# A change to a kernel

A Trainium2 kernel in raw Bass. Each change is traced through the code before it is run; then its result is given, and at the end why.

## The reference

~~~python
import numpy as np
import jax
import jax.numpy as jnp
def _softmax(x, axis=-1):
    return jax.nn.softmax(x, axis=axis)
def _gelu(x):
    return jax.nn.gelu(x, approximate=True)
def _silu(x):
    return jax.nn.silu(x)
def _sigmoid(x):
    return jax.nn.sigmoid(x)
def _layernorm(x, axis=-1, eps=1e-05):
    m = jnp.mean(x, axis=axis, keepdims=True)
    v = jnp.var(x, axis=axis, keepdims=True)
    return (x - m) / jnp.sqrt(v + eps)
def _scatter_add(tgt, idx, src, axis=0):
    return tgt.at[idx].add(src)
def _segment_sum(src, seg, n):
    return jax.ops.segment_sum(src, seg, n)
kernel_name = 'mk_gnn_resnorm_d2_gnn_r32_5a5948'
def setup_inputs(seed: int=0):
    np.random.seed(seed)
    _w = jnp.asarray
    def _rec_inputs():
        import jax
        import jax.numpy as jnp
        _gk = jax.random.key(seed)
        x = -0.0009044 + 1 * jax.random.normal(jax.random.fold_in(_gk, 1), (3125, 32), jnp.float32)
        _s = jax.random.randint(jax.random.fold_in(_gk, 2), (50000,), 0, 3125, jnp.int32)
        _d = jax.random.randint(jax.random.fold_in(_gk, 3), (50000,), 0, 3125, jnp.int32)
        _loop = jnp.arange(3125, dtype=jnp.int32)
        src = jnp.concatenate([_s, _d, _loop])
        dst = jnp.concatenate([_d, _s, _loop])
        _o = jnp.argsort(dst, stable=True)
        src = src[_o]
        dst = dst[_o]
        edge_attr_16 = 0.000254156 + 0.999948 * jax.random.normal(jax.random.fold_in(_gk, 12), (103125, 16), jnp.float32)
        return (x, src, dst, edge_attr_16)
    x, src, dst, edge_attr_16 = _rec_inputs()
    def _L0_gnn_setup():
        import jax, jax.numpy as jnp
        import numpy as np
        N_NODES = 50000
        N_EDGES = 25000
        NODE_D, EDGE_D = (32, 16)
        FLOW_IN, FLOW_H, FLOW_OUT = (2 * NODE_D + EDGE_D, 64, 64)
        NODE_H, NODE_OUT = (64, 32)
        def _mlp(h, W1, b1, W2, b2):
            h = jax.nn.relu(h @ W1 + b1)
            return h @ W2 + b2
        key = jax.random.key(seed)
        ks = jax.random.split(key, 8)
        return {'x': jax.random.normal(ks[0], (N_NODES, NODE_D), dtype=jnp.float32), 'edge_index': jax.random.randint(ks[1], (2, N_EDGES), 0, N_NODES, dtype=jnp.int64), 'edge_attr': jax.random.normal(ks[2], (N_EDGES, EDGE_D), dtype=jnp.float32), 'Wf1': jax.random.normal(ks[3], (FLOW_IN, FLOW_H), dtype=jnp.float32) * (1.0 / np.sqrt(FLOW_IN)), 'bf1': jnp.zeros((FLOW_H,), dtype=jnp.float32), 'Wf2': jax.random.normal(ks[4], (FLOW_H, FLOW_OUT), dtype=jnp.float32) * (1.0 / np.sqrt(FLOW_H)), 'bf2': jnp.zeros((FLOW_OUT,), dtype=jnp.float32), 'Wn1': jax.random.normal(ks[5], (FLOW_OUT, NODE_H), dtype=jnp.float32) * (1.0 / np.sqrt(FLOW_OUT)), 'bn1': jnp.zeros((NODE_H,), dtype=jnp.float32), 'Wn2': jax.random.normal(ks[6], (NODE_H, NODE_OUT), dtype=jnp.float32) * (1.0 / np.sqrt(NODE_H)), 'bn2': jnp.zeros((NODE_OUT,), dtype=jnp.float32)}
    _L0_gnn_all = _L0_gnn_setup()
    _L0_gnn_in = {k: v for k, v in _L0_gnn_all.items() if k in ('Wf1', 'bf1', 'Wf2', 'bf2', 'Wn1', 'bn1', 'Wn2', 'bn2')}
    del _L0_gnn_all
    def _L1_gnn_setup():
        import jax, jax.numpy as jnp
        import numpy as np
        N = 3125
        E = 50000
        F_IN = 32
        F_OUT = 32
        key = jax.random.key(seed)
        k1, k2, k3, k4, k5 = jax.random.split(key, 5)
        x = jax.random.normal(k1, (N, F_IN), dtype=jnp.float32)
        edge_src = jax.random.randint(k2, (E,), 0, N, dtype=jnp.int32)
        edge_dst = jax.random.randint(k3, (E,), 0, N, dtype=jnp.int32)
        bound = 1.0 / np.sqrt(2 * F_IN)
        W = jax.random.uniform(k4, (2 * F_IN, F_OUT), minval=-bound, maxval=bound, dtype=jnp.float32)
        b = jax.random.uniform(k5, (F_OUT,), minval=-bound, maxval=bound, dtype=jnp.float32)
        return {'x': x, 'W': W, 'b': b, 'edge_src': edge_src, 'edge_dst': edge_dst}
    _L1_gnn_all = _L1_gnn_setup()
    _L1_gnn_in = {k: v for k, v in _L1_gnn_all.items() if k in ('W', 'b')}
    del _L1_gnn_all
    return {'x': x, 'src': src, 'dst': dst, 'edge_attr_16': edge_attr_16, 'L0_gnn_Wf1': _L0_gnn_in['Wf1'], 'L0_gnn_bf1': _L0_gnn_in['bf1'], 'L0_gnn_Wf2': _L0_gnn_in['Wf2'], 'L0_gnn_bf2': _L0_gnn_in['bf2'], 'L0_gnn_Wn1': _L0_gnn_in['Wn1'], 'L0_gnn_bn1': _L0_gnn_in['bn1'], 'L0_gnn_Wn2': _L0_gnn_in['Wn2'], 'L0_gnn_bn2': _L0_gnn_in['bn2'], 'L1_gnn_W': _L1_gnn_in['W'], 'L1_gnn_b': _L1_gnn_in['b']}
def reference(x, src, dst, edge_attr_16, L0_gnn_Wf1, L0_gnn_bf1, L0_gnn_Wf2, L0_gnn_bf2, L0_gnn_Wn1, L0_gnn_bn1, L0_gnn_Wn2, L0_gnn_bn2, L1_gnn_W, L1_gnn_b):
    import jax
    import jax.numpy as jnp
    def _L0_gnn_ref(x, edge_index, edge_attr, Wf1, bf1, Wf2, bf2, Wn1, bn1, Wn2, bn2):
        import jax, jax.numpy as jnp
        import numpy as np
        N_NODES = 50000
        N_EDGES = 25000
        NODE_D, EDGE_D = (32, 16)
        FLOW_IN, FLOW_H, FLOW_OUT = (2 * NODE_D + EDGE_D, 64, 64)
        NODE_H, NODE_OUT = (64, 32)
        def _mlp(h, W1, b1, W2, b2):
            h = jax.nn.relu(h @ W1 + b1)
            return h @ W2 + b2
        past, future = (edge_index[0], edge_index[1])
        x_p = x[past]
        x_f = x[future]
        flow_fwd = jnp.concatenate([x_f, x_p, edge_attr], axis=1)
        flow_bwd = jnp.concatenate([x_p, x_f, edge_attr], axis=1)
        flow_total_in = jnp.concatenate([flow_fwd, flow_bwd], axis=0)
        flow_processed = _mlp(flow_total_in, Wf1, bf1, Wf2, bf2)
        dest = jnp.concatenate([future, past], axis=0)
        flow_total = jax.ops.segment_sum(flow_processed, dest, num_segments=x.shape[0])
        return _mlp(flow_total, Wn1, bn1, Wn2, bn2)
    def _L1_gnn_ref(x, W, b, edge_src, edge_dst):
        import jax, jax.numpy as jnp
        import numpy as np
        N = 3125
        E = 50000
        F_IN = 32
        F_OUT = 32
        n = x.shape[0]
        msgs = x[edge_src]
        summed = jax.ops.segment_sum(msgs, edge_dst, num_segments=n)
        cnt = jax.ops.segment_sum(jnp.ones_like(edge_dst, dtype=x.dtype), edge_dst, num_segments=n)
        neigh_mean = summed / jnp.maximum(cnt, 1.0)[:, None]
        h = jnp.concatenate([x, neigh_mean], axis=1)
        return jax.nn.relu(h @ W + b)
    edge_index = jnp.stack([src, dst])
    x = _layernorm(x + _L0_gnn_ref(x, edge_index, edge_attr_16, L0_gnn_Wf1, L0_gnn_bf1, L0_gnn_Wf2, L0_gnn_bf2, L0_gnn_Wn1, L0_gnn_bn1, L0_gnn_Wn2, L0_gnn_bn2), axis=-1)
    x = _layernorm(x + _L1_gnn_ref(x, L1_gnn_W, L1_gnn_b, src, dst), axis=-1)
    return x
_drawn_inputs = setup_inputs
def setup_inputs(seed=0):
    import zlib
    import numpy as np
    out = dict(_drawn_inputs(seed))
    spreads = {'L0_gnn_bf1': (0.0, 0.1),
     'L0_gnn_bf2': (0.0, 0.1),
     'L0_gnn_bn1': (0.0, 2.0),
     'L0_gnn_bn2': (0.0, 2.0)}
    factors = {}
    for name, (base, spread) in spreads.items():
        noise = np.random.default_rng([zlib.crc32(name.encode()), seed]).standard_normal(out[name].shape)
        drawn = base * np.exp(spread * noise) if base else spread * noise
        out[name] = jnp.asarray(drawn.astype(out[name].dtype))
    for name, factor in factors.items():
        out[name] = (out[name] * factor).astype(out[name].dtype)
    return out
~~~

## The kernel

This version passes the check below. Parts that the changes do not touch are left out, as marked.

~~~python
import concourse.bass as bass
from concourse import mybir
from contextlib import ExitStack
P = 128
N, F = 3125, 32
E, FE = 103125, 16
HID = 64
NB = 25
NP = NB * P
NPS = NP + P
PAD_NODE = N
TRASH = N + 1
CHUNKS = [(j, min(4, NB - j)) for j in range(0, NB, 4)]
G = 4
GS = 6
CS = G * GS
ES = CS * P
NS = -(-E // ES)
NG = NS * GS
EP = NS * ES
HW = HID + 1
SW = F + 1
# ... lines 23 to 37 stand in the diff
    u16, bf16 = mybir.dt.uint16, mybir.dt.bfloat16
    ALU, ACT, AX = mybir.AluOpType, mybir.ActivationFunctionType, mybir.AxisListType.X
    ds = bass.ds
    SRC, DST = 0, 1
    ctx = ExitStack()
    with ctx:
        def sb(name, shape, dt=fp32):
            return ctx.enter_context(nc.sbuf_tensor(name, shape, dt))
        def pb(name, shape):
            return ctx.enter_context(nc.psum_tensor(name, shape, fp32))
        def sem(name):
            return ctx.enter_context(nc.semaphore(name))
# ... lines 50 to 54 left out
        xn = sb("xn", [P, NB, F])
        xparts = sb("xparts", [P, NB, XW], bf16)
# ... lines 57 to 85 left out
        ident = sb("ident", [P, P])
# ... lines 87 to 96 left out
        xs = xs_room[0:XW, :]
# ... lines 98 to 100 left out
        flag = sb("flag", [1, 1], i32)
# ... lines 102 to 115 stand in the diff
        trash_shift = [sb(f"trash_shift{i}", [P, NS, CS]) for i in range(2)]
        base_before = sb("base_before", [P, NS + 1], i32)
        same = [sb("same_src", [P, R, G, P])[:, :, :, :], ring(R * G * 2 * HID, R, P)]
        earlier = sb("earlier", [P, G, P])
        dup = sb("dup", [P, G])
# ... lines 121 to 127 stand in the diff
        spare = [ends_bc[i][:, :, :].rearrange("p a e -> p (a e)").bitcast(fp32) for i in range(2)]
        def two(room, rows, at):
            return room[0:rows, at:at + 8 * P].rearrange("k (a n) -> k a n", a=2)
        nT, uT, fT = two(spare[0], 2 * F + 1, 0), two(spare[0], HID + 1, 8 * P), two(spare[0], HID, 16 * P)
        xT, hT = two(spare[1], F + 1, 0), two(spare[1], HW, 8 * P)
# ... lines 133 to 140 stand in the diff
        s_ends = sem("ends_in")
# ... lines 142 to 146 left out
        s_xTc = sem("xT_copied")
# ... lines 148 to 161 left out
        s_ea = [sem(f"ea_landed{r}") for r in range(R)]
# ... lines 163 to 169 stand in the diff
        s_T = sem("eaT_made")
        s_Tc = sem("eaT_copied")
# ... lines 172 to 178 left out
        s_one = sem("one_hots_made")
        s_xg = sem("features_gathered")
        s_xgc = sem("features_copied")
        s_one1 = sem("l1_one_hots_made")
        s_xg1 = sem("l1_features_gathered")
        s_xg1c = sem("l1_features_copied")
# ... lines 185 to 195 left out
        s_sqd = sem("sqrt_done")
# ... lines 197 to 203 stand in the diff
        s_sums1 = sem("l1_sums_ready")
# ... lines 205 to 210 left out
        W_DMAS = 2 * G + 2 + 1 + 1 + 2 + 2 + 2 * PARTS
# ... lines 212 to 218 stand in the diff
        @block.sync
        def _(sp):
            sp.wait_ge(s_zero, 1)
            sp.dma_start(xn[0:FULLX, :, :], x.rearrange("(p j) f -> p j f", j=NB)).then_inc(s_x, 16)
            cut0 = (NS - 1) * ES
            cut1 = cut0 + FULLE * CS
            for side, e in ((DST, dst), (SRC, src)):
# ... lines 226 to 245 left out
            def program(windows):
                if windows:
                    sp.wait_ge(s_tab, 32)
                def load_ea(n, s, g):
                    sp.wait_ge(s_T, n + 1)
                    cols = slice(g * G, (g + 1) * G)
                    if isinstance(s, int) and s == NS - 1:
                        first, rest = s * ES, min(G, RESTE - g * G)
                        sp.dma_start(ea_in[g % R][0:FULLE, :, :],
                                     ea[first:first + FULLE * CS, :].rearrange("(p c) f -> p c f", c=CS)[:, cols, :]).then_inc(s_ea[g % R], 16)
                        first += FULLE * CS + g * G
                        sp.dma_start(ea_in[g % R][FULLE:FULLE + 1, 0:rest, :],
                                     ea[first:first + rest, :].rearrange("(p c) f -> p c f", p=1)).then_inc(s_ea[g % R], 16)
# ... lines 259 to 261 left out
                def load_supertile(s):
                    if windows:
                        first = sp.value_load(base_i[0:1, ds(s, 1)], min_val=0, max_val=NP - P)
                        sp.dma_start(win_rows[:, ds(s % 2, 1), :].rearrange("p a f -> p (a f)"),
                                     row_table[DST][ds(first, P), :]).then_inc(s_win_in, 16)
                    for side in range(2):
                        sp.dma_start(ends_bc[side][:, ds(s % 2, 1), :].rearrange("p a e -> p (a e)"),
                                     bc_rows(side, s)).then_inc(s_bc[side], 16)
# ... lines 270 to 276 stand in the diff
                load_supertile(0)
# ... lines 278 to 286 left out
                again = SRC if windows else DST
                sp.wait_ge(s_n[7], NC)
                if windows:
                    sp.wait_ge(s_one, NS * NB)
                sp.dma_start(ends_bc[again][:, 0, :], bc_rows(again, 0)).then_inc(s_bc[again], 16)
                with sp.Fori(1, NS) as s:
                    if windows:
                        sp.wait_ge(s_one1, (s - 1) * NB + 1)
                    else:
                        sp.wait_ge(s_mask1, (s - 1) * GS + 1)
                    sp.dma_start(ends_bc[again][:, ds(s % 2, 1), :].rearrange("p a e -> p (a e)"), bc_rows(again, s)).then_inc(s_bc[again], 16)
                if not windows:
                    for t in range(G):
                        sp.wait_ge(s_put1[t], 16 * (1 + NG))
                        sp.dma_start(parts[:, t, :, 0:SW], nei_sum[t][0:NP, :].rearrange("(p j) f -> p j f", j=NB)).then_inc(s_parts1, 16)
# ... lines 302 to 310 left out
        def _(pool):
# ... lines 312 to 322 left out
            def program(windows):
                sides = (SRC,) if windows else (SRC, DST)
                if not windows:
                    for t in range(G):
                        pool.dma_start(nei_sum[t].rearrange("(p j) f -> p (j f)", p=P), zrow[:, 0:NPS // P * SW]).then_inc(s_put1[t], 16)
                    for t in range(G):
# ... lines 329 to 339 stand in the diff
                                .then_inc(s_got[side][o % depth][c], 16)
                def scatter(n, g):
# ... lines 342 to 346 left out
                    for j, side in enumerate(sides):
                        for c in range(G):
# ... lines 349 to 351 left out
                            pool.indirect_dma_start(
                                out=hid_sum[c], in_=sums[side][:, g % 2, c, :], in_offset=None,
                                out_offset=bass.IndirectOffsetOnAxis(ap=put_idx[side][g][:, c:c + 1], axis=0),
# ... lines 355 to 364 stand in the diff
                    if scatter:
                        scatter(s * GS + g, g)
                with pool.Fori(0, NS - 1) as s:
                    for g in range(GS):
                        step(s, g, gather, scatter)
                for g in range(GS):
                    step(NS - 1, g, gather, scatter)
# ... lines 372 to 381 stand in the diff
                            .then_inc(s_got1[o % depth][c], 16)
                def scatter1(n, g):
# ... lines 384 to 388 left out
                    for c in range(G):
                        pool.indirect_dma_start(
# ... lines 391 to 398 stand in the diff
                for g in range(GS):
                    step(NS - 1, g, gather1, None if windows else scatter1)
# ... lines 401 to 405 left out
        def _(act):
# ... lines 407 to 413 stand in the diff
                act.dma_start(Wends[0:F, (2 + k) * HID:(3 + k) * HID], Wf1[F * (1 - k):F * (2 - k), :]).then_inc(s_we, 16)
# ... lines 415 to 418 left out
            for q, (j0, nj) in enumerate(CHUNKS):
                if q + 1 < NC:
                    copy_xT(q + 1)
                if nj > 2:
                    act.wait_ge(s_rows, q + 1)
                    nc.scalar.activation(tables[:, j0 + 2:j0 + nj, :],
                                         (ps_pre[1], ps_dd[SRC][1])[q % 2][:, 0:(nj - 2) * 4 * HID]
                                         .rearrange("p (j f) -> p j f", f=4 * HID), ACT.Copy).then_inc(s_rowsa, 1)
# ... lines 427 to 429 left out
            for c in range(G):
                for k in range(2):
                    act.dma_start(Cblk[c * FE:(c + 1) * FE, c, k * HID:(k + 1) * HID], Wf1[2 * F:2 * F + FE, :]).then_inc(s_w, 16)
# ... lines 433 to 440 left out
            for side in range(2):
                for h in range(2):
                    act.wait_ge(s_endsT, 2 * side + h + 1)
                    nc.scalar.activation(ends_T[side][:, 4 * h:4 * h + 4, :],
                                         (ps_pre[0], ps_pre[1])[h][0:TC, :].rearrange("r (t p) -> r t p", t=4), ACT.Copy).then_inc(s_endsTc, 1)
            act.wait_ge(s_flag, 1)
            fast = act.value_load(flag[0:1, 0:1], min_val=0, max_val=1)
            def program(windows):
# ... lines 449 to 455 stand in the diff
                    if g in mine:
                        act.wait_ge(s_add, s * k_mine + mine.index(g) + 1)
                        before = pre_sum[:, g % 2, :]
                    else:
                        act.wait_ge(s_pre, n + 1)
                        before = ps_pre[g % 2][:, :]
                    nc.scalar.activation(
                        hid[:, g % 2, :, :].rearrange("p c (k f) -> p c k f", k=2)[:, :, :, 0:HID],
                        before.rearrange("p (c k f) -> p c k f", c=G, k=2), ACT.Relu).then_inc(s_hid, 1)
# ... lines 465 to 471 stand in the diff
                    for k, (to, scalars, others) in enumerate(jobs):
# ... lines 473 to 478 left out
                    last.then_inc(made, 1)
# ... lines 480 to 493 left out
                def copy_sums(n, g):
                    act.wait_ge(s_B, R + n + 1)
                    act.wait_ge(s_sums_free, n + 1)
                    for side in sides:
                        last = nc.scalar.activation(
                            sums[side][:, g % 2, :, :],
                            ps_dd[side][g % 2][:, 0:G * HW].rearrange("p (c f) -> p c f", c=G), ACT.Copy)
                    last.then_inc(s_sums, 1)
# ... lines 502 to 507 stand in the diff
                    more = not (isinstance(s, int) and g + 2 >= GS)
                    if windows and g == BY_PE[0] - 1:
                        copy_xs(s)
# ... lines 511 to 518 stand in the diff
                for g in range(GS):
                    step(NS - 1, g)
                for t in range(NC + 2):
                    if 1 <= t <= NC:
# ... lines 523 to 525 left out
                        nc.scalar.activation(fT[:, q % 2, 0:w], ps_dd[0][q % 2][0:HID, 0:w], ACT.Copy).then_inc(s_n[3], 1)
                    if 2 <= t:
# ... lines 528 to 530 left out
                        nc.scalar.activation(uT[0:HID, q % 2, 0:w], ps_dd[1][q % 2][0:HID, 0:w], ACT.Relu, bias=bn1s[:, 0:1]).then_inc(s_n[5], 1)
                act.wait_ge(s_sq, 1)
                nc.scalar.activation(stat[:, 2, :], stat[:, 1, :], ACT.Sqrt, bias=eps[:, 0:1], scale=1.0 / F).then_inc(s_sqd, 1)
                def masks1(n, s, g):
# ... lines 535 to 538 left out
                    else:
                        act.wait_ge(s_bc[DST], 16 * (s + 1 + NS))
                        equal([job_same(DST, s, g)], n, s_apart1, s_mask1, g % R)
                def copy_sums1(n, g):
                    act.wait_ge(s_B1, R + n + 1)
                    act.wait_ge(s_sums1_free, n + 1)
                    nc.scalar.activation(
                        sums[DST][:, g % 2, :, 0:SW],
                        ps_dd[DST][g % 2][:, 0:G * SW].rearrange("p (c f) -> p c f", c=G), ACT.Copy).then_inc(s_sums1, 1)
                def copy_xg(s):
                    act.wait_ge(s_xg1, HOT + (s + 1) * NB)
# ... lines 550 to 556 stand in the diff
                masks1(1, 0, 1)
                def step1(s, g):
                    n = s * GS + g
                    if windows and g == BY_PE[0] - 1:
# ... lines 561 to 563 left out
                    if not (isinstance(s, int) and g + 2 >= GS):
# ... lines 565 to 570 left out
                for q, (j0, nj) in enumerate(CHUNKS):
                    act.wait_ge(s_m[3], q + 1)
                    nc.scalar.activation(nT[0:2 * F, q % 2, 0:nj * P], ps_pre[q % 2][0:2 * F, 0:nj * P], ACT.Copy).then_inc(s_m[4], 1)
# ... lines 574 to 580 left out
        def _(dve):
# ... lines 582 to 606 left out
            v.tensor_scalar(ident[:, :], row_no[:, :], col_no[:, 0:1], None, ALU.is_equal).then_inc(s_const, 1)
# ... lines 608 to 632 left out
            v.tensor_scalar(flag[:, :], ps_win[0:1, 0:1], -1.0, None, ALU.is_lt).then_inc(s_flag, 1)
# ... lines 634 to 639 left out
            split(xn).then_inc(s_xp, 1)
# ... lines 641 to 648 left out
            def program(windows):
                chain[0] = before
                sides = (SRC,) if windows else (SRC, DST)
                mine, depth = plan(windows)
                k_mine = len(mine)
# ... lines 654 to 661 left out
                def rows(small):
# ... lines 663 to 681 left out
                def window_T(n, s, g):
                    if windows:
                        dve.wait_ge(s_bc[DST], 16 * (s + 1))
# ... lines 685 to 687 left out
                def add(n, s, g):
                    o = mine.index(g)
                    dve.wait_ge(s_pre, n + 1)
                    for side in sides:
                        for c in range(G):
                            dve.wait_ge(s_got[side][o % depth][c], 16 * (s * (k_mine // depth) + o // depth + 1))
# ... lines 694 to 701 left out
                def flush(s, signal, sums_of, ready, need):
                    first = dve.value_load(base_before[0:1, ds(s, 1)], min_val=0, max_val=NP - P)
                    dve.wait_ge(ready, need)
                    for whole, bank, width in sums_of:
                        last = v.tensor_tensor(whole[0:width, ds(first, P)], whole[0:width, ds(first, P)], bank[0:width, 0:P], ALU.add)
                    last.then_inc(signal, 1)
                def one_hots(s, piece, again, used, made):
# ... lines 709 to 721 stand in the diff
                        copy_idx(s, o, which, signal)
                    elif not (isinstance(s, int) and s == NS - 1):
                        copy_idx(s + 1, o - k_mine, which, signal)
                for o in range(depth):
                    copy_idx(0, o, sides, s_idx)
                window_T(0, 0, 0)
# ... lines 728 to 734 stand in the diff
                    if more:
                        window_T(n + 1, s + (g + 1) // GS, (g + 1) % GS)
                    if g in mine:
                        add(n, s, g)
                        next_idx(s, g, sides, s_idx)
                    if windows and g == 0:
                        flush(s, s_win_free, [(hid_win_sum, ps_win, HW)], s_B, R + s * GS)
# ... lines 742 to 759 left out
                for t in range(NC + 3):
                    if t < NC:
                        j0, nj = CHUNKS[t]
                        dve.wait_ge(s_n[0], t + 1)
                        v.tensor_tensor(hT[:, t % 2, 0:nj * P].rearrange("f (j p) -> f j p", j=nj),
                                        ps_pre[t % 2][0:HW, 0:nj * P].rearrange("f (j p) -> f j p", j=nj),
                                        hid_cols[:, j0:j0 + nj, :], ALU.add).then_inc(s_n[1], 1)
                    if t >= 3:
# ... lines 768 to 774 stand in the diff
                        return small.rearrange("p (j a) -> p j a", a=1).to_broadcast([P, NB, F])
# ... lines 776 to 790 left out
                def prep1(n, s, g):
# ... lines 792 to 796 left out
                    if not windows:
                        dve.wait_ge(s_mask1, n + 1)
                        dedup(DST, s, g, after).then_inc(s_prep1, 1)
                for o in range(depth):
                    copy_idx(0, o, (SRC,), s_idx1)
                prep1(0, 0, 0)
# ... lines 803 to 809 stand in the diff
                    if g + 1 < GS:
                        prep1(n + 1, s, g + 1)
                    elif not (isinstance(s, int) and s == NS - 1):
# ... lines 813 to 815 left out
                    ahead(s, g, NS, s_xg1, s_one1)
                    if g in mine:
# ... lines 818 to 825 left out
                if windows:
                    flush(NS, s_win1_free, win1_sums, s_B1, R + NG)
                    for h, (j0, nj) in enumerate(((0, 15), (15, 10))):
                        dve.wait_ge(s_m[0], h + 1)
                        v.tensor_copy(total[:, j0:j0 + nj, :],
                                      ps_pre[h][:, 0:nj * SW].rearrange("p (j f) -> p j f", j=nj)).then_inc(s_m[1], 1)
                else:
# ... lines 833 to 835 left out
                    v.tensor_tensor(total[:, :, :], parts[:, 0, :, 0:SW], parts[:, 2, :, 0:SW], ALU.add).then_inc(s_m[1], 2)
# ... lines 837 to 854 left out
        def _(pe):
            pe.wait_ge(s_const, 1)
            pe.wait_ge(s_x, 16)
# ... lines 858 to 864 stand in the diff
            for q, (j0, nj) in enumerate(CHUNKS):
                if q + 1 < NC:
                    x_T(q + 1)
                pe.wait_ge(s_xTc, q + 1)
# ... lines 869 to 871 left out
                for j in range(nj):
# ... lines 873 to 878 left out
            for side in range(2):
                pe.wait_ge(s_endsf, side + 1)
                for h in range(2):
                    if side:
                        pe.wait_ge(s_endsTc, h + 1)
                    for t in range(4):
                        first = (4 * h + t) * TC
# ... lines 886 to 888 left out
            nc.tensor.matmul(ps_win[0:1, 0:1], reach[:, 3:4], ones[:, 0:1], start=True, stop=True).then_inc(s_far, 1)
            pe.wait_ge(s_flag, 1)
            fast = pe.value_load(flag[0:1, 0:1], min_val=0, max_val=1)
            def program(windows):
# ... lines 893 to 896 left out
                def ea_T(n, s, g):
                    loads = s * (GS // R) + g // R + 1
                    if isinstance(s, int) and s == NS - 1:
                        loads += g // R + 1
                    pe.wait_ge(s_ea[g % R], 16 * loads)
                    if windows and g == 0:
# ... lines 903 to 916 stand in the diff
                        for c in range(G):
                            last = nc.tensor.matmul(ps_pre[g % 2][:, c * 2 * HID:(c + 1) * 2 * HID], in_winT[:, g % R, c, :],
                                                    win_rows[:, ds(s % 2, 1), :].rearrange("p a f -> p (a f)"),
                                                    start=False, stop=c == G - 1 and not by_pe)
                    if by_pe:
                        pe.wait_ge(s_xgc, s * len(BY_PE) + BY_PE.index(g) + 1)
                        for c in range(G):
                            e0 = (BY_PE.index(g) * G + c) * P
# ... lines 925 to 949 stand in the diff
                            pe.wait_ge(s_win_free, s + 1)
                        for c in range(G):
                            nc.tensor.matmul(ps_win[0:HW, 0:P], hid[:, g % 2, c, 0:HW], in_win[:, g % R, c, :],
                                             start=g == 0 and c == 0, stop=g == GS - 1 and c == G - 1)
                    for side in sides:
                        for c in range(G):
                            h0 = HW * (1 - side)
                            last = nc.tensor.matmul(ps_dd[side][g % 2][:, c * HW:(c + 1) * HW], same[side][:, g % R, c, :],
# ... lines 958 to 960 left out
                if windows:
                    pe.wait_ge(s_xp, 1)
                    pe.sem_inc(s_xg, HOT)
                    pe.sem_inc(s_xg1, HOT)
# ... lines 965 to 971 stand in the diff
                    if g + 1 < GS:
# ... lines 973 to 984 stand in the diff
                for s in (NS - 2, NS - 1):
# ... lines 986 to 988 left out
                for t in range(NC + 3):
                    if t < NC:
                        j0, nj = CHUNKS[t]
# ... lines 992 to 994 left out
                    if 1 <= t <= NC:
# ... lines 996 to 998 left out
                        nc.tensor.matmul(ps_dd[0][q % 2][0:HID, 0:w], Wf2b[:, :], hT[:, q % 2, 0:w], start=True, stop=True).then_inc(s_n[2], 1)
                    if 2 <= t <= NC + 1:
# ... lines 1001 to 1003 left out
                        nc.tensor.matmul(ps_dd[1][q % 2][0:HID, 0:w], Wn1s[:, :], fT[:, q % 2, 0:w], start=True, stop=True).then_inc(s_n[4], 1)
                    if t >= 3:
                        q = t - 3
                        pe.wait_ge(s_n[5], q + 1)
# ... lines 1008 to 1014 stand in the diff
# ... lines 1015 to 1017 left out
                    if g not in mine:
                        turn = BY_PE.index(g)
                        pe.wait_ge(s_xg1c, s * len(BY_PE) + turn + 1)
# ... lines 1021 to 1026 left out
                    for c in range(G):
                        pe.wait_ge(s_got1[o % depth][c], 16 * (s * (len(mine) // depth) + o // depth + 1))
                    for c in range(G):
                        if windows:
                            last = nc.tensor.matmul(ps_win[0:SW, 0:P], got1[:, o % depth, c, :], in_win[:, g % R, c, :],
                                                    start=o == 0 and c == 0, stop=g == mine[-1] and c == G - 1)
                        else:
                            last = nc.tensor.matmul(ps_dd[DST][g % 2][:, c * SW:(c + 1) * SW], same[DST][:, g % R, c, :],
                                                    got1[:, o % depth, c, :], start=True, stop=True)
                    last.then_inc(s_B1, 1)
                if windows:
# ... lines 1038 to 1049 stand in the diff
                for g in range(GS):
                    step1(NS - 1, g)
                if windows:
# ... lines 1053 to 1055 left out
                    for h, (j0, nj) in enumerate(((0, 15), (15, 10))):
# ... lines 1057 to 1062 left out
                def cat_T(q):
                    j0, nj = CHUNKS[q]
# ... lines 1065 to 1083 left out
_OUTS = [((N, F), 'float32')]
def kernel(**inputs):
# ... lines 1086 to 1100 left out
    got = tuple(r.results[0][f"out_{i}_dram"] for i in range(len(_OUTS)))
    return got[0]
~~~

## The check

Each version is built for the chip and then run in the instruction-level simulator with its race detector on. The run must end, and the outputs must be finite and agree with the reference within bounds. A version can fail by a data race, a semaphore race, a deadlock, NaN or inf, wrong values, a read of memory that it has not written, or a refusal by the build. The simulator fills memory that was never written with NaN and refuses most reads of bytes that still belong to an earlier tile.

## Change 1, to the kernel above

~~~diff
--- before.py
+++ after.py
@@ -23,15 +23,17 @@
 R = 3
 PARTS = 3
 XW = PARTS * F
-BY_PE = (4, 5)
+BY_PE = (3, 4, 5)
 WIDE = len(BY_PE) * G * P
-HOT = 12
-PIECES = {GS - 1: range(0, 7), 0: range(7, 13), 1: range(13, 19), 2: range(19, NB)}
+HOT = 8
+PIECES = {3: range(0, 5), 4: range(5, 10), 5: range(10, 15), 0: range(15, 20), 1: range(20, NB)}
+EARLY = (3, 4, 5)
 TC = 102
 EPS = 1e-5
 FULLX = N // NB
 ELAST = E - (NS - 1) * ES
 FULLE, RESTE = ELAST // CS, ELAST % CS
+assert NB % HOT == 1
 assert TRASH + P <= NPS and FULLX * NB == N and NS * CS % TC == 0
 def build(nc, x, src, dst, ea, Wf1, bf1, Wf2, bf2, Wn1, bn1, Wn2, bn2, W, b, out):
     fp32, i32, u32 = mybir.dt.float32, mybir.dt.int32, mybir.dt.uint32
@@ -102,14 +104,14 @@
         ends_bc = [sb(f"ends_bc{i}", [P, 2, ES], u16) for i in range(2)]
         ea_in = [sb(f"ea_in{r}", [P, G, FE]) for r in range(R)]
         win_rows = sb("win_rows", [P, 2, 2 * HID])
-        get_idx = [[sb(f"get_idx{i}_{r}", [P, G], u32) for r in range(4)] for i in range(2)]
+        get_idx = [[sb(f"get_idx{i}_{r}", [P, G], u32) for r in range(R)] for i in range(2)]
         put_idx = [[sb(f"put_idx{i}_{r}", [P, G], u32) for r in range(GS)] for i in range(2)]
         one_of = sb("one_of", [P, HOT, WIDE], bf16)
         no_hots = one_of[:, :, :].rearrange("p j e -> p (j e)").bitcast(fp32)
         def ring(at, depth, width):
             return no_hots[:, at:at + depth * G * width].rearrange("p (r c f) -> p r c f", r=depth, c=G)
-        got = [sb("got_src", [P, 4, G, 2 * HID])[:, :, :, :], ring(0, R, 2 * HID)]
-        got1 = sb("nei_rows", [P, 4, G, SW])
+        got = [sb("got_src", [P, R, G, 2 * HID])[:, :, :, :], ring(0, R, 2 * HID)]
+        got1 = sb("nei_rows", [P, R, G, SW])
         xg = sb("xg", [P, WIDE // P, XW + 1], bf16)
         in_win_b = sb("in_win_b", [P, len(BY_PE), G, P], bf16)
         apart = [sb(f"apart{i}", [P, G, P]) for i in range(4)]
@@ -121,7 +123,7 @@
         shift = sb("shift", [P, G])
         in_win = sb("in_win", [P, R, G, P])
         in_winT = sb("in_winT", [P, R, G, P])
-        eaT = sb("eaT", [G * FE, 2, P])
+        eaT = sb("eaT", [G * FE, R, P])
         pre_sum = sb("pre_sum", [P, 2, G * 2 * HID])
         hid = sb("hid", [P, 2, G, 2 * HW])
         sums = [sb("sums_src", [P, 2, G, HW])[:, :, :, :], ring(R * G * (2 * HID + P), 2, HW)]
@@ -133,8 +135,10 @@
         cat = zrow[:, 0:NB * 2 * F].rearrange("p (j f) -> p j f", j=NB)
         ps_pre = [pb(f"ps_pre{i}", [P, 512]) for i in range(2)]
         ps_dd = [[pb(f"ps_dd{i}_{j}", [P, 512]) for j in range(2)] for i in range(2)]
-        ps_eaT = pb("ps_eaT", [P, 512])
+        ps_more = pb("ps_more", [P, 512])
         ps_win = pb("ps_win", [P, 512])
+        ps_src = ps_dd[DST] + [ps_more]
+        EA_T = 512 - P
         s_w = sem("weights_in")
         s_we = sem("first_weights_in")
         s_x = sem("x_in")
@@ -163,7 +167,7 @@
         s_win_in = sem("win_rows_landed")
         s_bc = [sem(f"ends_bc_landed{i}") for i in range(2)]
         s_idx = sem("get_idx_ready")
-        s_got = [[[sem(f"got{i}_{r}_{c}") for c in range(G)] for r in range(4)] for i in range(2)]
+        s_got = [[[sem(f"got{i}_{r}_{c}") for c in range(G)] for r in range(R)] for i in range(2)]
         s_link = sem("prep_chain")
         s_winT = sem("window_T_ready")
         s_prep = sem("prep_ready")
@@ -197,7 +201,7 @@
         s_x1 = sem("x1_ready")
         s_x1t = sem("x1_table_written")
         s_idx1 = sem("l1_get_idx_ready")
-        s_got1 = [[sem(f"l1_got_{r}_{c}") for c in range(G)] for r in range(4)]
+        s_got1 = [[sem(f"l1_got_{r}_{c}") for c in range(G)] for r in range(R)]
         s_link1 = sem("l1_prep_chain")
         s_prep1 = sem("l1_prep_ready")
         s_B1 = sem("l1_rows_used")
@@ -212,7 +216,7 @@
         NC = len(CHUNKS)
         def plan(windows):
             mine = [g for g in range(GS) if not (windows and g in BY_PE)]
-            return mine, (4 if windows else 3)
+            return mine, R
         def bc_rows(side, s):
             return ends_list[side][ds(s * ES, ES)].rearrange("(a n) -> a n", a=1).to_broadcast([P, ES])
         block = ctx.enter_context(nc.Block())
@@ -270,7 +274,7 @@
                 def supertile(s, first=False):
                     for g in range(GS):
                         load_ea(s * GS + g, s, g)
-                        if g == 1 and not (isinstance(s, int) and s == NS - 1):
+                        if g == 3 and not (isinstance(s, int) and s == NS - 1):
                             sp.wait_ge(s_pre, s * GS + 1)
                             sp.wait_ge(s_prep, s * GS + 1)
                             load_supertile(s + 1)
@@ -329,11 +333,11 @@
                         pool.wait_ge(s_put1[t], 16)
                 mine, depth = plan(windows)
                 k_mine = len(mine)
-                def gather(m, o):
+                def gather(m, o, columns=range(G)):
                     pool.wait_ge(s_idx, m + 1)
                     pool.nop(nofuse=True)
                     for side in sides:
-                        for c in range(G):
+                        for c in columns:
                             pool.indirect_dma_start(
                                 out=got[side][:, o % depth, c, :], out_offset=None, in_=row_table[side],
                                 in_offset=bass.IndirectOffsetOnAxis(ap=get_idx[side][o % depth][:, c:c + 1], axis=0))\
@@ -355,10 +359,21 @@
                                 compute_op=ALU.add).then_inc(s_put[c], 16)
                 pool.sem_inc(s_sums_free, 1)
                 lead = depth - 1
-                for o in range(lead):
-                    gather(o, o)
+                halves = (range(0, G // 2), range(G // 2, G))
+                def first(gather):
+                    for o in range(lead):
+                        gather(o, o)
+                    if windows:
+                        gather(lead, lead, halves[0])
+                first(gather)
                 def step(s, g, gather, scatter):
-                    if g in mine:
+                    if windows:
+                        if g == 0:
+                            gather(s * k_mine + lead, lead, halves[1])
+                        elif not (isinstance(s, int) and s == NS - 1):
+                            o = (g - 1) // 2
+                            gather((s + 1) * k_mine + o, o, halves[(g - 1) % 2])
+                    elif g in mine:
                         o = mine.index(g)
                         if not (isinstance(s, int) and o + lead >= k_mine):
                             gather(s * k_mine + o + lead, (o + lead) % k_mine)
@@ -372,10 +387,10 @@
                 pool.wait_ge(s_x1t, 16)
                 if not windows:
                     pool.sem_inc(s_sums1_free, 1)
-                def gather1(m, o):
+                def gather1(m, o, columns=range(G)):
                     pool.wait_ge(s_idx1, m + 1)
                     pool.nop(nofuse=True)
-                    for c in range(G):
+                    for c in columns:
                         pool.indirect_dma_start(
                             out=got1[:, o % depth, c, 0:F], out_offset=None, in_=x1_table,
                             in_offset=bass.IndirectOffsetOnAxis(ap=get_idx[SRC][o % depth][:, c:c + 1], axis=0))\
@@ -391,8 +406,7 @@
                             out=nei_sum[c], in_=sums[DST][:, g % 2, c, 0:SW], in_offset=None,
                             out_offset=bass.IndirectOffsetOnAxis(ap=put_idx[DST][g][:, c:c + 1], axis=0),
                             compute_op=ALU.add).then_inc(s_put1[c], 16)
-                for o in range(lead):
-                    gather1(o, o)
+                first(gather1)
                 with pool.Fori(0, NS - 1) as s:
                     for g in range(GS):
                         step(s, g, gather1, None if windows else scatter1)
@@ -407,7 +421,7 @@
             def copy_xT(q):
                 act.wait_ge(s_xT, q + 1)
                 w = CHUNKS[q][1] * P
-                nc.scalar.activation(xT[0:F, q % 2, 0:w], (ps_eaT, ps_win)[q % 2][0:F, 0:w], ACT.Copy).then_inc(s_xTc, 1)
+                nc.scalar.activation(xT[0:F, q % 2, 0:w], (ps_more, ps_win)[q % 2][0:F, 0:w], ACT.Copy).then_inc(s_xTc, 1)
             both = Wf1[0:2 * F, :].rearrange("(k r) f -> r k f", k=2)
             act.dma_start(Wends[0:F, 0:2 * HID].rearrange("r (k f) -> r k f", k=2), both).then_inc(s_we, 16)
             for k in range(2):
@@ -449,7 +463,7 @@
                 sides = (SRC,) if windows else (SRC, DST)
                 def copy_eaT(n, g):
                     act.wait_ge(s_T, R + n + 1)
-                    nc.scalar.activation(eaT[:, g % 2, :], ps_eaT[0:G * FE, 0:P], ACT.Copy).then_inc(s_Tc, 1)
+                    nc.scalar.activation(eaT[:, g % R, :], ps_dd[SRC][(g + 1) % 2][0:G * FE, EA_T:512], ACT.Copy).then_inc(s_Tc, 1)
                 mine, depth = plan(windows)
                 k_mine = len(mine)
                 def relu(n, s, g):
@@ -465,7 +479,7 @@
                 def copy_xs(s):
                     act.wait_ge(s_xg, HOT + (s + 1) * NB)
                     for k in range(len(BY_PE)):
-                        nc.scalar.activation(xs[:, k * G * P:(k + 1) * G * P], ps_dd[DST][k][0:XW, :], ACT.Copy).then_inc(s_xgc, 1)
+                        nc.scalar.activation(xs[:, k * G * P:(k + 1) * G * P], ps_src[k][0:XW, :], ACT.Copy).then_inc(s_xgc, 1)
                 def col(side, s, g, c):
                     return ends_f[side][:, :].rearrange("p (s c) -> p s c", s=NS)[:, ds(s, 1), g * G + c:g * G + c + 1].rearrange("p a c -> p (a c)")
                 def equal(jobs, n, distance, made, room=0):
@@ -502,6 +516,7 @@
                 masks(0, 0, 0)
                 copy_eaT(0, 0)
                 copy_eaT(1, 1)
+                copy_eaT(2, 2)
                 masks(1, 0, 1)
                 def step(s, g):
                     n = s * GS + g
@@ -511,8 +526,9 @@
                     relu(n, s, g)
                     if more:
                         masks(n + 2, s + (g + 2) // GS, (g + 2) % GS)
-                        copy_eaT(n + 2, (g + 2) % GS)
                     copy_sums(n, g)
+                    if not (isinstance(s, int) and g + R >= GS):
+                        copy_eaT(n + R, (g + R) % GS)
                 with act.Fori(0, NS - 1) as s:
                     for g in range(GS):
                         step(s, g)
@@ -550,7 +566,7 @@
                     act.wait_ge(s_B1, R + s * GS + 1)
                     for k in range(len(BY_PE)):
                         nc.scalar.activation(xg[:, k * G:(k + 1) * G, 0:XW],
-                                             ps_dd[DST][k][:, 0:G * XW].rearrange("p (c f) -> p c f", c=G), ACT.Copy).then_inc(s_xg1c, 1)
+                                             ps_src[k][:, 0:G * XW].rearrange("p (c f) -> p c f", c=G), ACT.Copy).then_inc(s_xg1c, 1)
                 if not windows:
                     act.sem_inc(s_sums1, 2)
                 masks1(0, 0, 0)
@@ -709,13 +725,13 @@
                     if piece[0] == 0:
                         dve.wait_ge(s_bc[SRC], 16 * (s + 1 + again))
                     for j in piece:
-                        dve.wait_ge(used, s * NB + j + 1)
+                        dve.wait_ge(used, s * NB + (HOT if j == 0 else j + 1))
                         v.tensor_scalar(one_of[:, j % HOT, :],
                                         ends_bc[SRC][:, ds(s % 2, 1), BY_PE[0] * G * P:BY_PE[0] * G * P + WIDE].rearrange("p a e -> p (a e)"),
                                         node_no[:, j:j + 1], None, ALU.is_equal).then_inc(made, 1)
                 def ahead(s, g, again, used, made):
-                    if windows and g in PIECES and not (isinstance(s, int) and g == GS - 1):
-                        one_hots(s + 1 if g == GS - 1 else s, PIECES[g], again, used, made)
+                    if windows and g in PIECES and not (isinstance(s, int) and g in EARLY):
+                        one_hots(s + 1 if g in EARLY else s, PIECES[g], again, used, made)
                 def next_idx(s, g, which, signal):
                     o = mine.index(g) + depth
                     if o < k_mine:
@@ -728,7 +744,8 @@
                 prep(0, 0, 0)
                 if windows:
                     v.memset(ps_win[:, :], 0.0).then_inc(s_winz, 1)
-                    one_hots(0, PIECES[GS - 1], 0, s_xg, s_one)
+                    for g in EARLY:
+                        one_hots(0, PIECES[g], 0, s_xg, s_one)
                 def step(s, g):
                     n = s * GS + g
                     more = not (isinstance(s, int) and n == NG - 1)
@@ -768,7 +785,7 @@
                         j0, nj = CHUNKS[t - 3]
                         dve.wait_ge(s_n[6], t - 2)
                         v.tensor_tensor(y[:, j0:j0 + nj, :], xn[:, j0:j0 + nj, :],
-                                        (ps_eaT, ps_win)[(t - 3) % 2][:, 0:nj * F].rearrange("p (j f) -> p j f", j=nj),
+                                        (ps_more, ps_win)[(t - 3) % 2][:, 0:nj * F].rearrange("p (j f) -> p j f", j=nj),
                                         ALU.add).then_inc(s_n[7], 1)
                 def layer_norm(dest, source, turn):
                     def across(small):
@@ -803,7 +820,8 @@
                 if windows:
                     v.memset(ps_win[:, :], 0.0)
                     v.memset(ps_dd[SRC][1][:, :], 0.0).then_inc(s_winz, 1)
-                    one_hots(0, PIECES[GS - 1], NS, s_xg1, s_one1)
+                    for g in EARLY:
+                        one_hots(0, PIECES[g], NS, s_xg1, s_one1)
                     dve.wait_ge(s_winz, 2)
                 def step1(s, g):
                     n = s * GS + g
@@ -858,7 +876,7 @@
             def x_T(q):
                 j0, nj = CHUNKS[q]
                 for j in range(nj):
-                    last = nc.tensor.transpose((ps_eaT, ps_win)[q % 2][0:F, j * P:(j + 1) * P], xn[:, j0 + j, :], ident[:, :])
+                    last = nc.tensor.transpose((ps_more, ps_win)[q % 2][0:F, j * P:(j + 1) * P], xn[:, j0 + j, :], ident[:, :])
                 last.then_inc(s_xT, 1)
             x_T(0)
             pe.wait_ge(s_we, 16 * 5)
@@ -903,14 +921,14 @@
                         pe.wait_ge(s_win_in, 16 * (s + 1))
                     pe.nop(nofuse=True)
                     nc.tensor.transpose(
-                        ps_eaT[0:G * FE, 0:P],
+                        ps_dd[SRC][(g + 1) % 2][0:G * FE, EA_T:512],
                         ea_in[g % R][:, :, :].rearrange("p c f -> p (c f)"), ident[:, :]).then_inc(s_T, 1)
                 mine, depth = plan(windows)
                 def pre(n, s, g):
                     pe.wait_ge(s_Tc, n + 1)
                     if windows:
                         pe.wait_ge(s_winT, n + 1)
-                    last = nc.tensor.matmul(ps_pre[g % 2][:, :], eaT[:, g % 2, :],
+                    last = nc.tensor.matmul(ps_pre[g % 2][:, :], eaT[:, g % R, :],
                                             Cblk[:, :, :].rearrange("k c f -> k (c f)"), start=True, stop=not windows)
                     by_pe = g not in mine
                     if windows:
@@ -925,25 +943,31 @@
                             last = nc.tensor.matmul(ps_pre[g % 2][:, c * 2 * HID:(c + 1) * 2 * HID], xs[:, e0:e0 + P],
                                                     Wsrc[:, :], start=False, stop=c == G - 1)
                     last.then_inc(s_pre, 1)
-                def ahead(s, g, made, used, product):
-                    if windows and g in PIECES and not (isinstance(s, int) and s == NS - 1 and g == GS - 1):
+                def ahead(s, g, made, used, copied, product):
+                    if windows and g in PIECES and not (isinstance(s, int) and s == NS - 1 and g in EARLY):
+                        if PIECES[g][0] == 0 and not (isinstance(s, int) and s < 0):
+                            pe.wait_ge(copied, (s + 1) * len(BY_PE))
                         for j in PIECES[g]:
-                            pe.wait_ge(made, (s + 1 if g == GS - 1 else s) * NB + j + 1)
+                            pe.wait_ge(made, (s + 1 if g in EARLY else s) * NB + j + 1)
                             product(j).then_inc(used, 1)
                 def columns(j):
                     for k in range(len(BY_PE)):
-                        last = nc.tensor.matmul(ps_dd[DST][k][0:XW, :], xparts[:, j, :], one_of[:, j % HOT, k * G * P:(k + 1) * G * P],
+                        last = nc.tensor.matmul(ps_src[k][0:XW, :], xparts[:, j, :], one_of[:, j % HOT, k * G * P:(k + 1) * G * P],
                                                 start=j == 0, stop=j == NB - 1)
                     return last
                 def rows(j):
                     for k in range(len(BY_PE)):
                         for c in range(G):
                             e0 = (k * G + c) * P
-                            last = nc.tensor.matmul(ps_dd[DST][k][:, c * XW:(c + 1) * XW], one_of[:, j % HOT, e0:e0 + P], xparts[:, j, :],
+                            last = nc.tensor.matmul(ps_src[k][:, c * XW:(c + 1) * XW], one_of[:, j % HOT, e0:e0 + P], xparts[:, j, :],
                                                     start=j == 0 and c == 0, stop=j == NB - 1 and c == G - 1)
                     return last
                 def use(n, s, g):
                     pe.wait_ge(s_hid, n + 1)
+                    if g + R < GS:
+                        ea_T(n + R, s, g + R)
+                    elif not (isinstance(s, int) and s == NS - 1):
+                        ea_T(n + R, s + 1, g + R - GS)
                     pe.wait_ge(s_mask, n + 1)
                     if windows:
                         if g == 0:
@@ -965,7 +989,10 @@
                 ea_T(0, 0, 0)
                 pre(0, 0, 0)
                 ea_T(1, 0, 1)
-                ahead(-1, GS - 1, s_one, s_xg, columns)
+                pe.wait_ge(s_Tc, 1)
+                ea_T(2, 0, 2)
+                for g in EARLY:
+                    ahead(-1, g, s_one, s_xg, s_xgc, columns)
                 def step(s, g):
                     n = s * GS + g
                     end = isinstance(s, int) and s == NS - 1
@@ -973,12 +1000,8 @@
                         pre(n + 1, s, g + 1)
                     elif not end:
                         pre(n + 1, s + 1, 0)
-                    if g + 2 < GS:
-                        ea_T(n + 2, s, g + 2)
-                    elif not end:
-                        ea_T(n + 2, s + 1, g + 2 - GS)
                     use(n, s, g)
-                    ahead(s, g, s_one, s_xg, columns)
+                    ahead(s, g, s_one, s_xg, s_xgc, columns)
                 with pe.Fori(0, NS - 2) as s:
                     for g in range(GS):
                         step(s, g)
@@ -1008,7 +1031,7 @@
                         if q >= 2:
                             pe.wait_ge(s_n[7], q - 1)
                         for j in range(CHUNKS[q][1]):
-                            last = nc.tensor.matmul((ps_eaT, ps_win)[q % 2][:, j * F:(j + 1) * F], uT[:, q % 2, j * P:(j + 1) * P],
+                            last = nc.tensor.matmul((ps_more, ps_win)[q % 2][:, j * F:(j + 1) * F], uT[:, q % 2, j * P:(j + 1) * P],
                                                     Wn2b[:, :], start=True, stop=True)
                         last.then_inc(s_n[6], 1)
                 def use1(n, s, g):
@@ -1038,12 +1061,13 @@
                     pe.wait_ge(s_xp, 2)
                 pe.wait_ge(s_n[7], NC)
                 if windows:
-                    ahead(-1, GS - 1, s_one1, s_xg1, rows)
+                    for g in EARLY:
+                        ahead(-1, g, s_one1, s_xg1, s_xg1c, rows)
                 def step1(s, g):
                     if not windows:
                         pe.wait_ge(s_sums1, s * GS + g + 1)
                     use1(s * GS + g, s, g)
-                    ahead(s, g, s_one1, s_xg1, rows)
+                    ahead(s, g, s_one1, s_xg1, s_xg1c, rows)
                 with pe.Fori(0, NS - 1) as s:
                     for g in range(GS):
                         step1(s, g)
~~~

### Trace

1. Hunks in order.
- Constants: BY_PE (3,4,5), WIDE 1536, HOT 8, new PIECES, EARLY, assert 25 % 8 == 1 (holds).
- get_idx, got, got1, s_got, s_got1: depth 4 to 3; plan returns R.
- eaT: 3 slots. ps_eaT becomes ps_more; ps_src = ps_dd[DST] + [ps_more]; EA_T = 384.
- sp: load_supertile(s+1) at g == 3.
- pool: gathers in halves, `first`.
- act: copy_eaT reads ps_dd[SRC][(g+1)%2][0:64, 384:512], lead 3, placed after copy_sums; copy_xs, copy_xg read ps_src.
- dve: one_hots wait for j == 0, EARLY pieces.
- pe: ea_T moves into use; ahead waits on `copied`; columns, rows write ps_src.

2. Sizes. one_of is 8·1536 = 12·1024 elements, unchanged, so the ring views hold. NS = ceil(103125/3072) = 34, NG = 204. The shape of xs_room is left out; the SBUF total cannot be formed. ps_dd[SRC] columns: use writes 0:260, the transpose 384:512. The Trainium skill, PSUM — Partial Sum Buffer, states that two engines on one bank and quadrant collide even at disjoint columns, so each such pair needs an order.

3. Prologue transposes. ea_T(0) goes to bank [1], ea_T(1) to [0], ea_T(2) to [1]. pre(0) waits s_Tc ≥ 1, repeated by `pe.wait_ge(s_Tc, 1)`, so copy 0 is done before ea_T(2). use(0) issues ea_T(3) into [0] and then the sums into [0]; can copy_eaT(1) still read [0]? pre(1) precedes use(0) and waits s_Tc ≥ 2. Closed. use(1) writes [1]; pre(2) waits s_Tc ≥ 3, covering copy 2.

4. Steady state of ps_dd[SRC][n%2]. ea_T(n+3) has g+3, bank (g+4)%2 = g%2, the bank of use(n). Earlier readers: copy_sums(n−2) and copy_eaT(n+1), both in ACT step n−2. pre(n+1), ahead of use(n), waits s_Tc ≥ n+2, the completion of copy_eaT(n+1), which follows copy_sums(n−2) in the ACT queue; use(n) also waits `s_hid` ≥ n+1. Can copy_eaT(n+3) overlap use(n)'s matmuls? It follows copy_sums(n), which waits s_B ≥ R+n+1. In the last supertile, g = 3..5 has no transpose; n=203 relies on s_hid for copy_sums(201), as the sums always did.

5. eaT slot. copy_eaT(n+3) overwrites slot g%3, last read by pre(n). It waits s_T ≥ R+(n+3)+1, raised by a transpose issued after pre(n); the same page states matmuls complete in program order. Closed by s_T.

6. ea_in. `sp.wait_ge(s_T, n + 1)` with the start offset R implied by `R + n + 1` means ea_T(n−3) done. load_ea(n+3) waits ea_T(n) only. sp order: load_ea(6s+3), then s_pre and s_prep ≥ 6s+1. load_ea(6s+4) is needed in use(6s+1), while pre(6s) and prep(6s) precede it. load_ea(6s+3) is needed in use(6s), hence the wait could not stay at g == 1; no cycle at g == 3.

7. When ends_bc(s+1) is needed. DVE step (s,3) runs one_hots(s+1), waiting s_bc[SRC] ≥ 16(s+2). The load needs ea_T(6s) (in use(6s−3)), pre(6s), prep(6s): all earlier than DVE step 3. PE's ea_T for (s+1,0) sits in use(6s+3) and waits s_win_in ≥ 16(s+2): same conditions. No deadlock.

8. What does that load overwrite? ends_bc[SRC] slot (s+1)%2, last holding supertile s−1. DVE reads it in one_hots(s−1) up to step (s−1,1); prep(6s) comes later on DVE, so s_prep covers it. ACT masks for s−1 precede the copy_eaT calls of later steps; masks for (s−1,5) run in step (s−1,3), and pre(6s) waits s_Tc ≥ 6s+1, copy_eaT(6s) in step (s−1,3) after masks. Closed through s_pre. win_rows slot: last read by pre(6s−1), covered by s_pre.

9. one_of ring. s_xg starts at 8; value 8+m means m products done. For (s,j≥1): wait 25s+j+1, products through global 25s+j−8 done. j ≥ 8: slot last used by j−8, same supertile. j = 1..7: slot j was last used by (s−1, 16+j), global 25s+j−9, covered. j = 0: slot 0 last used by (s−1,24), needing 8+25s; the code waits `s * NB + HOT`. For s=0: 8, met by the initial increment. Prologue: pieces 0..14 on DVE; j = 8..14 wait PE products 0..6, which PE issues in its prologue after ea_T(2), needing only s_Tc ≥ 1 and s_ea. pre(0) needs window_T(0), before one_hots on DVE. No cycle.

10. ps_src reuse. PE step (s,3): waits s_xgc ≥ 3(s+1) before start=True at j=0. copy_xs(s) runs in ACT step g == 2 and waits all 25 products of s, done in PE step (s,1). PE step (s,2) begins with pre(g=3), waiting s_xgc ≥ 3s+1; copy_xs comes before relu in ACT step 2 and needs nothing from PE step 2. xs overwrite: previous readers pre(s−1, 3..5) precede the products of (s,1) on PE. Closed by s_xg.

11. ps_more in layer 0 prologue: last read by copy_xT on ACT, before copy_eaT(0); s_Tc ≥ 1 covers it. In layer 1: `pe.wait_ge(s_n[7], NC)` precedes rows. Each bank has one start at j==0, c==0; later columns overwrite on cleared bits. xg guard `s_B1 ≥ R + s*GS + 1` covers use1(s−1,5).

12. Gathers, windows, k_mine 3, depth 3. first: m=0,1 whole, m=2 columns 0,1; g=0 columns 2,3 of m=3s+2. g=1,2: slot 0 of s+1, g=3,4 slot 1, g=5 slot 2 first half. Each waits s_idx ≥ m+1, raised by next_idx after add(s,o); add(s,0) needs only slot 0. Scatters between them depend on earlier steps. Each column lands once per supertile, matching add's 16(s+1). get_idx slot o is rewritten after add(s,o), which waits all four columns. The body of copy_idx and the waits in step1 are left out.

13. Layer 1 reload of ends_bc[SRC]. The sp lines are unchanged: for s, `sp.wait_ge(s_one1, (s - 1) * NB + 1)`, the first one-hot of s−1 done, so all of s−2 is done on DVE. DVE needs load s at step (s−1,3); satisfied since step (s−2,3). No cycle. Slot 1 for s=1 aliases spare[1] (xT, hT), behind s_n[7] ≥ NC.

14. Layer 1 bank ps_dd[SRC][1] is memset before the window sums; its last layer 0 users are unchanged in order apart from transposes, which end at use(200).

15. Weighing. No printed line leaves an unordered pair or a cycle. The riskiest new access is the transpose into the sums bank in use(n), closed by `pe.wait_ge(s_Tc, n + 1)` in pre(n+1); next the slot 0 one-hot, closed by the HOT wait. The remaining exposure is xs_room's shape and SBUF space. The forecast is a pass.

Verdict before the run: it passes the check (chance of passing: 66 in 100).

### Result

The version passed the check.

## Why change 1 passed

A near version gave wrong values:

~~~text
output 0 (3125, 32): relative error 7.155e-02 (under 2e-2 is asked for); farthest at (3070, 7): 0.9452067613601685 for 0.3733694851398468
~~~

From that version to this one:

~~~diff
--- before.py
+++ after.py
@@ -529,5 +529,5 @@
                     copy_sums(n, g)
                     if not (isinstance(s, int) and g + R >= GS):
-                        copy_eaT(n + R, g)
+                        copy_eaT(n + R, (g + R) % GS)
                 with act.Fori(0, NS - 1) as s:
                     for g in range(GS):
~~~

The change moves the edge-attribute transpose from one fixed bank into a bank chosen by group parity, so writer and reader must be given the same group index. This rule comes from the code.

`use(n)` calls `ea_T(n + R, s, g + R)`, or passes `g + R - GS`. The transpose writes `ps_dd[SRC][(g + 1) % 2]` with that index, which is bank (g+4)%2 = g%2. `copy_eaT` uses its `g` twice: for the slot `eaT[:, g % R, :]` and for the bank `(g + 1) % 2`. The call `copy_eaT(n + R, (g + R) % GS)` gives slot g%3 and bank g%2, matching the writer.

The near version passes plain `g`. The slot is still right, since (g+3)%3 = g%3, but R = 3 is odd, so the bank flips to (g+1)%2. Columns `EA_T:512` of that bank hold the transpose of group n+2. Groups 3 to 203 therefore get the previous group's edge attributes.

That read is still ordered. It follows `copy_sums(n, g)`, and the next transpose into that bank waits on `s_hid` for a later `relu`. The data is written and finite, which fits the message: wrong values, relative error 7.155e-02 against 2e-2. The message names no instruction; the one differing line fixes the cause. A chip run: not run.

The trace in hindsight. Step 4 decided it: writer bank g%2 and its ordering. It assumed the copy reads that bank and never evaluated `(g + R) % GS`, the line the near version broke.

Step 6, "hence the wait could not stay at g == 1", does not follow: pre(6s) is issued before use(6s−1), so it needs neither load 6s+2 nor 6s+3; that variant is not run.

Step 9, "needing only s_Tc ≥ 1 and s_ea", is false: `s_xp`, `s_win_in` and `s_winT` are also waited on.

Step 13, "Slot 1 for s=1 aliases spare[1] (xT, hT)", is false: `SRC` is 0, so `ends_bc[SRC]` is `spare[0]`, and its slot 1 overlaps the second half of `uT` and all of `fT`. The guard it names, `s_n[7]` ≥ NC, still covers their last reads.

Step 14 is off by one for its bank: `use(200)` puts the last transpose into bank [0], and the last one into `ps_dd[SRC][1]` is in `use(199)`.

Steps 5 and 6 inferred the start offset R of `s_T`; steps 2 and 12 rested on left-out lines. The pass settles the `xs_room` shape and SBUF space for the build.

To carry over. When a buffer becomes rotated and its lead changes, evaluate every modulus that the passed index feeds, at both the writer's and the reader's call. An index that is right modulo the slot count (3) can be wrong modulo the bank count (2), and no wait exposes it.
